# A change to a kernel

A Trainium2 kernel in raw Bass. Each change is traced through the code before it is run; then its result is given, and at the end why.

## The inputs

From the reference program:

~~~python
kernel_name = 'mk_gnn_preln_d4_gnn_r8_73d48a'
~~~

The reference program's inputs, by name, type and shape:

~~~text
x: float32 [6250, 64]
src: int32 [200000]
dst: int32 [200000]
edge_attr_64: float32 [200000, 64]
edge_weight: float32 [200000]
L0_gnn_W1: float32 [64, 64]
L0_gnn_b1: float32 [64]
L0_gnn_W2: float32 [64, 64]
L0_gnn_b2: float32 [64]
L0_gnn_G1: float32 [64, 64]
L0_gnn_g1: float32 [64]
L0_gnn_G2: float32 [64, 64]
L0_gnn_g2: float32 [64]
L1_gnn_W: float32 [64, 64]
L1_gnn_b: float32 [64]
L2_gnn_W: float32 [64, 64]
L2_gnn_b: float32 [64]
L3_gnn_Wl0: float32 [64, 64]
L3_gnn_bl0: float32 [64]
L3_gnn_Wr0: float32 [64, 64]
L3_gnn_Wl1: float32 [64, 64]
L3_gnn_bl1: float32 [64]
L3_gnn_Wr1: float32 [64, 64]
~~~

## The kernel

This version passes the check below. Parts that the changes do not touch are left out, as marked.

~~~python
import concourse.bass as bass
from concourse import mybir
from contextlib import ExitStack
P = 128
N_NODES, N_EDGES, D = 6250, 200000, 64
NW = -(-N_NODES // P)
NWP = NW + NW % 2
NODES = NW * P
DUMMY = NODES - 1
CH = 512
R = 8
EDGES = -(-N_EDGES // (R * P)) * R * P
TILES = EDGES // P
# ... lines 14 to 16 left out
TSTEPS = TILES + NW - 1
R0 = 4
TURNS = TSTEPS // R
BLOCKS = NW * NW
BSTEPS = TILES + BLOCKS - 1
G = 4
UNITS = BSTEPS // G
# ... lines 24 to 30 stand in the diff
MW = D + 1
EPS = 1e-5
def ds(start, size):
    return bass.DynSlice(start, size)
def wait(eng, sem, value):
    if not isinstance(value, int) or value > 0:
        eng.wait_ge(sem, value)
def gnn_kernel(nc, x, edge_t, dst_tiles, src_tiles, src_rows, dst_rows, w_rows, w1g1, w2g2, b1g1, b2g2,
               w_gcn, w_l2, w_l0, w_r0, w_l1, w_r1, b_gcn, b_l2, b_l0, b_l1, out):
    f32, bf16, i32 = mybir.dt.float32, mybir.dt.bfloat16, mybir.dt.int32
    ALU, ACT, AX = mybir.AluOpType, mybir.ActivationFunctionType, mybir.AxisListType
    ctx = ExitStack()
    with ctx:
        def sb(name, shape, dt=f32):
            return ctx.enter_context(nc.sbuf_tensor(name, shape, dt))
        def sem(name):
# ... lines 47 to 53 stand in the diff
        ACC = sb("ACC", [P, NWP, MW])
        s12 = sb("s12", [P, 2 * WIDE])
        s1v, s2v = s12[:, 0:WIDE], s12[:, WIDE:2 * WIDE]
        S1 = s1v[:, 0:NWP * D].rearrange("p (a b) -> p a b", b=D)
        S2 = s2v[:, 0:NWP * D].rearrange("p (a b) -> p a b", b=D)
        count = sb("count", [P, NWP])
        scale1 = sb("scale1", [P, NWP])
        scale2 = sb("scale2", [P, NWP])
        scale3 = sb("scale3", [P, NWP])
# ... lines 63 to 70 left out
        laid = sb("laid", [P, 3 * TSTEPS])
        skey = laid[:, 0:TSTEPS]
        sget = laid[:, TSTEPS:2 * TSTEPS].bitcast(i32)
        swgt = laid[:, 2 * TSTEPS:3 * TSTEPS]
        hilo = sb("hilo", [P, 2 * TILES])
# ... lines 76 to 82 left out
        run = skey[:, 0:TILES]
# ... lines 84 to 87 left out
        ident = sb("ident", [P, P])
        before = sb("before", [P, P])
# ... lines 90 to 96 left out
        mark = sb("mark", [32, P])
        block_at = sb("block_at", [32, P])
        parts = sb("parts", [P, ROWS // 4 * 4 + TCH])
        wst_i = sb("wst_i", [NW, 4], i32)
        wst = sb("wst", [NW, 4])
# ... lines 102 to 107 stand in the diff
        w2s = sb("w2s", [P, P])
        b1s = sb("b1s", [P, 1])
        b2s = H[:, 0:CH // D, :].rearrange("p a b -> p (a b)")
        b2t = H[:, CH // D:2 * CH // D, :].rearrange("p a b -> p (a b)")
        b2u = H[:, 2 * CH // D:3 * CH // D, :].rearrange("p a b -> p (a b)")
# ... lines 113 to 117 left out
        ring = sb("ring", [P, (UNITS - UNITS0) * G])
# ... lines 119 to 129 left out
        got = sb("got", [P, 2, R, D])
        oh = sb("oh", [P, 2, R, P])
# ... lines 132 to 137 left out
        flat = recf.rearrange("p t k -> p (t k)")
        same = flat[:, 0:BSTEPS + 1]
        sums = flat[:, BSTEPS + 1:BSTEPS + 1 + 2 * G * P].rearrange("p (r j n) -> p r j n", r=2, j=G)
        bone = flat[:, BSTEPS + 1 + 2 * G * P:BSTEPS + 1 + 4 * G * P].bitcast(bf16).rearrange(
            "p (r n j) -> p r n j", r=2, j=2 * G)
        bkey = [slot_i[:, :].bitcast(bf16).rearrange("p (u j) -> p u j", j=2 * G),
                ring[:, :].bitcast(bf16).rearrange("p (u j) -> p u j", j=2 * G)]
# ... lines 145 to 153 stand in the diff
        s_v = sem("s_v")
        s_cnt, s_tot, s_wst, s_wind, s_wsum, s_win = (sem(n) for n in ("s_cnt", "s_tot", "s_wst", "s_wind", "s_wsum", "s_win"))
        s_slot, s_stg, s_sc = sem("s_slot"), sem("s_stg"), [sem(f"s_sc{i}") for i in range(2)]
        s_xc = [sem(f"s_xc{i}") for i in range(R0)]
        s_mm1, s_h1, s_mm2, s_sl, s_msg, s_oh0, s_scat, s_acc = (sem(n) for n in (
            "s_mm1", "s_h1", "s_mm2", "s_sl", "s_msg", "s_oh0", "s_scat", "s_acc"))
        s_dp, s_do, s_dm = sem("s_dp"), sem("s_do"), sem("s_dm")
# ... lines 161 to 180 stand in the diff
        LINEARS = [1, 1, 2, 2]
        def load(eng, ap, top):
            _, values = nc.values_load_multi_w_load_instructions(
                ap, engines=[eng.engine], min_val=0, max_val=top,
                skip_runtime_bounds_check_because="counts of windows that have begun, the first of which always has, and steps at which they begin")
            return values
        def windows(eng, tab, s, n):
# ... lines 188 to 193 stand in the diff
            sp.dma_start(drow_i, dst_rows).then_inc(s_rows, 16)
            sp.dma_start(wrow, w_rows).then_inc(s_rows, 16)
            sp.dma_start(X[:, :, :], x).then_inc(s_x, 16)
            sp.dma_start(dtile_i, dst_tiles).then_inc(s_dt, 16)
            sp.dma_start(stile_i, src_tiles).then_inc(s_st, 16)
            sp.dma_start(w1s[:, :, :], w1g1.rearrange("p (h n) -> p h n", h=2)).then_inc(s_w, 16)
            sp.dma_start(b2s, b2g2).then_inc(s_w, 16)
            for to, of in [(w2s, w2g2), (b1s, b1g1)] + list(
                    zip(wns, (w_gcn, w_l2, w_l0, w_r0, w_l1, w_r1))) + list(zip(bns, (b_gcn, b_l2, b_l0, b_l1))):
                sp.dma_start(to[:, :], of).then_inc(s_w, 16)
            sp.wait_ge(s_win, 1)
            def chunk(s, u, w):
                c = less(s, w, CHUNKS - 1)
                wait(sp, s_mm1, s - R0 + 1)
                sp.dma_start(xs[:, u, :], edge_t[ds(c, 1), :, :].rearrange("a p e -> (a p) e")).then_inc(s_xc[u], 16)
# ... lines 209 to 213 left out
            for p in range(2):
                sp.wait_ge(s_sc[p], 16 * R * (TILES // R // 2))
            sp.wait_ge(s_kept, 1)
            sp.dma_start(rec[:, :, :], records.rearrange("(p t) k -> p t k", p=P)).then_inc(s_rec, 16)
            for k in range(2):
                sp.wait_ge(s_tab, k + 1)
                sp.dma_start(table.rearrange("(w p) f -> p w f", p=P), S1[:, 0:NW, :]).then_inc(s_tst, 16)
                rows = sget if k == 1 else dget
# ... lines 222 to 250 stand in the diff
            sp.dma_start(out[full * P:N_NODES, :], X[0:N_NODES - full * P, full, :]).then_inc(s_out, 16)
            sp.wait_ge(s_out, 32)
        @block.gpsimd
        def _(pool):
# ... lines 255 to 261 left out
            nc.gpsimd.memset(ident[:, :], 0.0).then_inc(s_pc, 1)
# ... lines 263 to 269 left out
            def scatter(i, p):
# ... lines 271 to 273 left out
                nc.gpsimd.tensor_copy(idx_s[:, p, :], slot_i[:, ds(t * R, R)]).then_inc(s_stg, 1)
                nc.gpsimd.tensor_copy(rec_s[:, p, :, :], rec[:, ds(t * R, R), :]).then_inc(s_stg, 1)
                pool.wait_ge(s_stg, t * 2 + 2)
                pool.sem_inc(s_begun, 1)
# ... lines 278 to 285 left out
            def gather(k, i, p):
                pool.wait_ge(s_idx[p], (i + (k * (TURNS // 2) + 1)) * 16)
                pool.sem_inc(s_begun, 1)
                for u in range(R):
                    pool.indirect_dma_start(got[:, p, u, :], None, table,
                                            bass.IndirectOffsetOnAxis(ap=idx_s[:, p, u:u + 1], axis=0)).then_inc(s_g[p], 16)
# ... lines 292 to 299 left out
        def _(act):
# ... lines 301 to 305 left out
            def silu1(s, u):
                act.wait_ge(s_mm1, s + 1)
                wait(act, s_mm2, s - 1)
                nc.scalar.activation(h1[:, u, :].rearrange("p (a b) -> p a b", a=2), ps[:, 2 * u:2 * u + 2, 0:CH // 2],
                                     ACT.Silu, bias=b1s[:, 0:1]).then_inc(s_h1, 1)
            def gate(s, u):
                act.wait_ge(s_mm2, s + 1)
                wait(act, s_msg, s - 1)
                v = ps[:, 4 + u, :].rearrange("p (q d) -> p q d", q=QT)
                nc.scalar.activation(sl[:, u, :, :], v[:, :, 0:D], ACT.Silu)
                nc.scalar.activation(th[:, u, :, :], v[:, :, D:2 * D], ACT.Tanh, scale=0.5).then_inc(s_sl, 1)
# ... lines 317 to 326 left out
            def linear(k):
                for g, pairs in enumerate(GROUPS):
                    for o in range(LINEARS[k]):
                        at_n[0] += 1
# ... lines 331 to 349 stand in the diff
                    if k < 2:
                        act.wait_ge(s_var, 3 + 2 * k)
                        sc = scale1 if k == 0 else scale2
                        nc.scalar.activation(sc[:, :], sc[:, :], ACT.Sqrt).then_inc(s_std, 1)
                if k == 0:
                    linear(0)
                    for g in range(0, BSTEPS, SPAN):
                        act.wait_ge(s_pl, g // SPAN + 1)
                        m = min(SPAN, BSTEPS - g)
# ... lines 359 to 377 stand in the diff
        @block.tensor
        def _(pe):
            pe.wait_ge(s_const, 6)
            pe.wait_ge(s_cnt, 1)
            nc.tensor.matmul(ps[:, 0, 0:NW], before[:, :], cnt[:, 0, :], start=True, stop=False)
            nc.tensor.matmul(ps[:, 0, 0:NW], ones[:, :], cex[:, 0, :], start=False, stop=True).then_inc(s_tot, 1)
            def blocks(i, p, first, last):
                pe.wait_ge(s_hp, i * 2 + (p + 1))
                for u in range(R):
                    ins = nc.tensor.matmul(ps[0:NW, 3, 0:NW], hone[:, p, 0, u, :], hone[:, p, 1, u, :], start=first and u == 0,
                                           stop=last and u == R - 1, skip_group_check=True)
                ins.then_inc(s_hm, 1)
# ... lines 390 to 398 left out
            for w in range(NW):
                ins = nc.tensor.matmul(ps[0:32, 0, 0:P], bhi[:, w, :], blo[:, w, :], start=w == 0, stop=w == NW - 1)
            ins.then_inc(s_bhm, 1)
            pe.wait_ge(s_pre, 1)
            nc.tensor.matmul(ps[0:32, 0, P:P + 1], before[0:32, 0:32], part[0:32, 0:1], start=True, stop=True).then_inc(s_prem, 1)
            for n, steps in enumerate((CSTEPS, TSTEPS, TSTEPS)):
                pe.wait_ge(s_wind, n + 1)
                nc.tensor.matmul(ps[0:1, 3, 0:NW], wst[:, 1:2], ident[0:NW, 0:NW], start=True, stop=True)
                for j in range(0, steps, 512):
                    m = min(512, steps - j)
                    last = nc.tensor.matmul(ps[0:1, 4 + j // 512, 0:m], ones[0:NW, 0:1], s2v[0:NW, TILES + j:TILES + j + m],
                                            start=True, stop=True)
                last.then_inc(s_wsum, 1)
# ... lines 412 to 414 left out
            def up(s, u):
                wait(pe, s_h1, s - 1)
                pe.wait_ge(s_xc[u], 16 * (s // R0 + 1) if isinstance(s, int) else (s - u) * (16 // R0) + 16)
                for h in range(2):
                    last = nc.tensor.matmul(ps[:, 2 * (u % 2) + h, 0:CH // 2], w1s[:, h, :],
                                            xs[:, u, :], start=True, stop=True)
                last.then_inc(s_mm1, 1)
            def mid(s, u):
# ... lines 423 to 425 left out
                for q in range(QT):
                    last = nc.tensor.matmul(ps[:, 4 + u, q * P:(q + 1) * P], h1[:, u, q * P:(q + 1) * P], w2s[:, :],
                                            start=False, stop=q == QT - 1)
                last.then_inc(s_mm2, 1)
            def scat(s, u):
# ... lines 431 to 433 left out
                for q in range(QT):
                    last = nc.tensor.matmul(ps[:, 6 + u, 0:MW], oh0[:, u, q, :], msg[:, u, q, :],
# ... lines 436 to 452 left out
            def degree(i, p, first, last):
                pe.wait_ge(s_do, i * 2 + (p + 1))
                for u in range(R):
                    ins = nc.tensor.matmul(ps[:, 7, 0:NW], ohd[:, u, :], ohw[:, u, :], start=first and u == 0,
                                           stop=last and u == R - 1, skip_group_check=True)
                ins.then_inc(s_dm, 1)
            at_n, ev_n = [0], [0]
            def linear(k):
                ws = {0: [0], 1: [1], 2: [2, 3], 3: [4, 5]}[k]
# ... lines 462 to 464 left out
                def turn(g):
                    for o in range(n_op):
                        for j, pair in enumerate(GROUPS[g]):
                            last = nc.tensor.transpose(ps[:, 2 * (g % 2) + o, j * P:(j + 1) * P],
                                                       srcs[o][:, 2 * pair:2 * pair + 2, :].rearrange("p a b -> p (a b)"),
                                                       ident[:, :])
                        last.then_inc(s_tp, 1)
                turn(0)
                for g in range(len(GROUPS)):
# ... lines 474 to 479 left out
                    for j in range(len(GROUPS[g])):
                        for o in range(n_op):
                            last = nc.tensor.matmul(ps[:, 4 + g % 2, j * P:(j + 1) * P], at[:, g % 2, o, j * P:(j + 1) * P],
                                                    wns[ws[o]][:, :], start=o == 0, stop=o == n_op - 1)
                    last.then_inc(s_y, 1)
# ... lines 485 to 491 stand in the diff
                ins.then_inc(s_mm, 1)
            def layout():
                pe.wait_ge(s_cast, 1)
                for k in range(3):
                    if k == 2:
                        pe.wait_ge(s_te, 1)
                    for c in range(TCH):
                        m = min(P, TILES - c * P)
                        last = nc.tensor.transpose(ps[0:m, 4 * (k % 2) + c // 4, c % 4 * P:c % 4 * P + P],
                                                   recf[:, c * P:c * P + m, k], ident[:, :])
                    last.then_inc(s_tr, 1)
                pe.wait_ge(s_te, 3)
                pe.wait_ge(s_ex, 1)
                for j in range(0, BSTEPS, 512):
                    m = min(512, BSTEPS - j)
                    last = nc.tensor.matmul(ps[:, j // 512, 0:m], ones[0:32, :], same[0:32, j:j + m], start=True, stop=True)
                last.then_inc(s_exm, 1)
                n_ex, n_sel = 1, 0
                for steps, keys in ((BSTEPS, 2), (TSTEPS, 3)):
                    for g in range(0, steps, SPAN):
# ... lines 512 to 514 left out
                        rows = 32 if keys == 2 else NW
                        nc.tensor.matmul(ps[:, 6, 0:m], ones[0:rows, :], tmp[3][0:rows, 0:m], start=True, stop=True).then_inc(s_exm, 1)
                        for c in range(TCH):
# ... lines 518 to 520 left out
                            for k in range(keys):
                                last = nc.tensor.matmul(ps[:, k, 0:m], tt[0:r, k, c, :], sel[0:r, c % 2, 0:m],
                                                        start=c == 0, stop=c == TCH - 1, skip_group_check=True)
                            last.then_inc(s_selm, 1)
            def unit(n, v):
                pe.wait_ge(s_bo, n + 1)
                wait(pe, s_bs, n * G - G)
                for j in range(G):
                    ins = nc.tensor.matmul(ps[:, 4 + v % 2, j * P:(j + 1) * P], bone[:, v % 2, :, j], bone[:, v % 2, :, G + j],
                                           start=True, stop=True)
                ins.then_inc(s_bm, 1)
# ... lines 532 to 538 left out
            with pe.Fori(1, DEGREE_TURNS // 2, 1) as i:
                for p in range(2):
# ... lines 541 to 543 left out
                    degree(i, p, False, p == 1)
            with pe.Fori(DEGREE_TURNS // 2, TURNS // 2, 1) as i:
# ... lines 546 to 548 left out
                add_up(1, 0, p)
            with pe.Fori(1, TURNS // 2, 1) as i:
                for p in range(2):
                    add_up(1, i, p)
# ... lines 553 to 574 stand in the diff
            chain = [0]
            def link(ins):
                chain[0] += 1
                ins.then_inc(s_v, 1)
                dve.wait_ge(s_v, chain[0])
# ... lines 580 to 582 left out
            link(V.tensor_single_scalar(tmp_i, srow_i, 7, op=ALU.logical_shift_right))
# ... lines 584 to 591 left out
            def tally(key):
                n = count_n[0]
                with dve.Fori(0, NW, 1) as w:
                    V.tensor_scalar(mask, key, wcol[:, ds(w, 1)], None, ALU.is_equal, ALU.add,
                                    accum_out=cnt[:, n, ds(w, 1)]).then_inc(s_v, 1)
# ... lines 597 to 599 left out
                V.tensor_tensor_scan(cex[:, n, 1:NW], ones[:, 0:NW - 1], cnt[:, n, 0:NW - 1], 0.0,
                                     ALU.mult, ALU.add).then_inc(s_cnt, 1)
# ... lines 602 to 606 left out
            with dve.Fori(0, NW, 1) as w:
                n0 = chain[0]
                V.tensor_scalar(mask, hi_f[:, :], wcol[:, ds(w, 1)], None, ALU.is_equal).then_inc(s_v, 1)
                dve.wait_ge(s_v, w * 3 + (n0 + 1))
                V.tensor_tensor_scan(run, ones[:, 0:1].broadcast_to([P, TILES]), mask, base[:, ds(w, 1)],
                                     ALU.mult, ALU.add).then_inc(s_v, 1)
# ... lines 613 to 672 left out
            for n, (bank, shift, last) in enumerate(((2, 9, CHUNKS - 1), (2, 7, TILES - 1), (1, 7, TILES - 1))):
# ... lines 674 to 683 left out
                tab = (dwin_c, dwin_t, swin_t)[n]
                for j in range(0, steps, 512):
                    m = min(512, steps - j)
                    ins = V.tensor_single_scalar(tab[:, j:j + m], ps[0:1, 4 + j // 512, 0:m], -1.0, op=ALU.add)
# ... lines 688 to 787 left out
            def degree(i, p):
                t = i * 2 + p
                wait(dve, s_dm, t)
                wide = lambda v, n: v.rearrange("p (r a) -> p r a", a=1).broadcast_to([P, R, n])
                V.tensor_tensor(ohd, iota_q.broadcast_to([P, R, P]), wide(lo_f[:, ds(t * R, R)], P), ALU.is_equal)
                V.tensor_tensor(ohw[:, :, :], wcol[:, :].rearrange("p (a n) -> p a n", a=1).broadcast_to([P, R, NW]),
                                wide(hi_f[:, ds(t * R, R)], NW), ALU.is_equal).then_inc(s_dp, 1)
                dve.wait_ge(s_dp, t + 1)
                V.tensor_tensor(ohw[:, :, :], ohw[:, :, :], wide(wgt[:, ds(t * R, R)], NW), ALU.mult).then_inc(s_do, 1)
# ... lines 797 to 825 left out
            def layout():
                dve.wait_ge(s_rec, 16)
                for k in range(2):
                    ins = V.tensor_copy(recf[:, :, k:k + 1], rec[:, :, k:k + 1])
# ... lines 830 to 845 left out
                for j in range(0, BSTEPS, 512):
                    m = min(512, BSTEPS - j)
                    ins = V.tensor_scalar(same[:, j:j + m], ps[:, j // 512, 0:m], -1.0, 1.0, ALU.mult, ALU.add)
                link(ins)
                n_ex, n_sel = 1, 0
                t_tile, t_a, t_b, t_rows = tmp[0:4]
                a_i, b_i = t_a.bitcast(i32), t_b.bitcast(i32)
                for steps, keys in ((BSTEPS, 2), (TSTEPS, 3)):
                    for g in range(0, steps, SPAN):
# ... lines 855 to 857 left out
                        if keys == 2:
                            V.tensor_tensor(*spanned(t_rows[0:32, 0:m], block_at, g // P, m // P)).then_inc(s_ex, 1)
# ... lines 860 to 863 left out
                        else:
                            V.tensor_scalar(t_rows[0:NW, 0:m], iota[0:NW, g:g + m], wst[:, 1:2], None, ALU.is_ge).then_inc(s_ex, 1)
# ... lines 866 to 870 left out
                        for c in range(TCH):
                            wait(dve, s_selm, n_sel - 1)
                            n_sel += 1
                            V.tensor_scalar(sel[:, c % 2, 0:m], t_tile[:, 0:m], parts[:, col + c:col + c + 1], None,
                                            ALU.is_equal).then_inc(s_sel, 1)
                        if keys == 2:
# ... lines 877 to 883 left out
                            for k, window in ((0, t_b), (1, t_a)):
                                u = 0
                                while u < m // G:
                                    u0 = g // G + u
                                    tab = int(u0 >= UNITS0)
                                    n = min(m // G - u, (UNITS if tab else UNITS0) - u0)
                                    to = bkey[tab][:, u0 - tab * UNITS0:u0 - tab * UNITS0 + n, G * k:G * k + G]
                                    by = lambda v: v[:, u * G:(u + n) * G].rearrange("p (u j) -> p u j", j=G)
                                    ins = V.scalar_tensor_tensor(out=to, in0=by(window), scalar=-float(P), in1=by(ps[:, k, :]),
                                                                 op0=ALU.mult, op1=ALU.add)
                                    u += n
                            link(ins)
                            spare_i, spare = sel[:, 0, 0:m].bitcast(i32), sel[:, 1, 0:m]
                            link(V.tensor_copy(spare_i, iota[:, 0:m]))
# ... lines 898 to 911 stand in the diff
                            link(V.tensor_scalar(t_a[:, 0:m], t_a[:, 0:m], -float(P), None, ALU.mult))
                            dve.wait_ge(s_selm, n_sel)
                            V.tensor_tensor(skey[:, g:g + m], ps[:, 0, 0:m], t_a[:, 0:m], ALU.add)
                            V.tensor_copy(sget[:, g:g + m], ps[:, 1, 0:m])
                            link(V.tensor_copy(swgt[:, g:g + m], ps[:, 2, 0:m]))
                V.tensor_copy(bone_iota, iota[:, 0:P].rearrange("p (n a) -> p n a", a=1).broadcast_to([P, P, 2 * G]))
                link(V.memset(sums[:, 1, G - 1:G, :], 0.0))
            def unit_ones(n, v, tab):
                wait(dve, s_bm, n - 1)
# ... lines 921 to 1009 stand in the diff
            V.memset(scale3[:, 0:1], 0.0).then_inc(s_op, 1)
            sc1 = lambda ww, nw: scale1[:, ww].rearrange("p (w a) -> p w a", a=1).broadcast_to([P, nw, D])
            products(lambda ww, nw, y: V.tensor_tensor(S1[:, ww, :], y, sc1(ww, nw), ALU.mult))
            V.tensor_copy(ACC[:, :, 0:D], S1[:, :, :]).then_inc(s_tab, 1)
            layout()
            spread(0)
            link(V.tensor_tensor(S1[:, :, :], ACC[:, :, 0:D], bc(scale1), ALU.mult))
            link(V.tensor_tensor(S1[:, :, :], S1[:, :, :], bias(bns[0], NWP), ALU.add))
            link(V.scalar_tensor_tensor(out=X[:, :, :], in0=S1[:, :, :], scalar=0.0, in1=X[:, :, :],
                                        op0=ALU.max, op1=ALU.add))
            layernorm()
            dve.wait_ge(s_dm, DEGREE_TURNS)
# ... lines 1022 to 1025 left out
            V.tensor_copy(ACC[:, :, 0:D], S1[:, :, :]).then_inc(s_tab, 1)
            spread(1)
            V.tensor_tensor(S1[:, :, :], ACC[:, :, 0:D], bc(scale2), ALU.mult).then_inc(s_op, 1)
            dve.wait_ge(s_op, 2)
            link(V.tensor_tensor(X[:, :, :], X[:, :, :], bias(bns[1], NWP), ALU.add))
            products(lambda ww, nw, y: V.tensor_tensor(X[:, ww, :], X[:, ww, :], y, ALU.add))
            layernorm()
            link(V.tensor_scalar(scale3[:, :], count[:, :], 1.0, None, ALU.max))
            link(V.reciprocal(scale3[:, :], scale3[:, :]))
# ... lines 1035 to 1049 stand in the diff
            link(V.tensor_scalar(H[:, :, :], S2[:, :, :], 0.0, None, ALU.max))
            V.memset(mean[:, 0:1], 0.0).then_inc(s_tab, 1)
            means(1)
            link(V.tensor_tensor(X[:, :, :], X[:, :, :], bias(bns[3], NWP), ALU.add))
            products(lambda ww, nw, y: V.tensor_tensor(X[:, ww, :], X[:, ww, :], y, ALU.add))
            V.memset(mean[:, 0:1], 0.0).then_inc(s_fin, 1)
def kernel(**inputs):
# ... lines 1057 to 1068 left out
    def rows(b):
# ... lines 1070 to 1103 left out
    return run(nc, [sent], core_ids=[0]).results[0]["out_0"]
~~~

## The check

Each version is built for the chip and then run in the instruction-level simulator with its race detector on. The run must end, and the outputs must be finite and agree with the reference within bounds. A version can fail by a data race, a semaphore race, a deadlock, NaN or inf, wrong values, a read of memory that it has not written, or a refusal by the build. The simulator fills memory that was never written with NaN and refuses most reads of bytes that still belong to an earlier tile.

## Change 1, to the kernel above

~~~diff
--- before.py
+++ after.py
@@ -24,7 +24,10 @@
 UNITS0 = TILES // R // 2 * 4
 ROWS = BSTEPS // P
 SPAN = 512
+DG = NW // 4
+PIECES = [6] * 7 + [7]
 TCH = -(-TILES // P)
+SPARE = (DG + 1) * NW * P * 4
 OVER = 65536 // NW + 1
 DEGREE_TURNS = TILES // R
 WIDE = 3328
@@ -47,7 +50,7 @@
             return ctx.enter_context(nc.semaphore(name))
         records = nc.dram_tensor("records", (EDGES, 4), i32).ap()
         table = nc.dram_tensor("table", (NODES, D), f32).ap()
-        dense = nc.dram_tensor("dense", ((NW + 2) * P * NW, P), f32).ap()
+        dense = nc.dram_tensor("dense", (SPARE + (2 * G + 1) * P * 4, P), f32).ap()
         places = nc.dram_tensor("places", (1, BSTEPS), i32).ap()
         X = sb("X", [P, NWP, D])
         H = sb("H", [P, NWP, D])
@@ -102,6 +105,7 @@
         wbeg = [sb(f"wbeg{i}", [1, NW], i32) for i in range(2)]
         dwin_c = sb("dwin_c", [1, CSTEPS], i32)
         place_s = dwin_c[:, 0:6 * G]
+        place_p = dwin_c[:, 6 * G:12 * G]
         dwin_t = sb("dwin_t", [1, TSTEPS], i32)
         swin_t = sb("swin_t", [1, TSTEPS], i32)
         w1s = sb("w1s", [P, 2, P])
@@ -145,9 +149,8 @@
         tt = s12[:, 0:3 * TCH * P].rearrange("p (k c e) -> p k c e", k=3, c=TCH)
         sel = s12[:, 3 * TCH * P:3 * TCH * P + 2 * SPAN].rearrange("p (r n) -> p r n", r=2)
         tmp = [H[:, SPAN // D * i:SPAN // D * (i + 1), :].rearrange("p a b -> p (a b)") for i in range(6)]
-        HALF = NW // 2 + 1
-        strips = [(flat[:, 0:HALF * P], flat[:, HALF * P:NW * P]),
-                  (laid[:, 0:HALF * P], hilo[:, 0:(NW - HALF) * P])]
+        pieces = [flat[:, 0:6 * SPAN], flat[:, 6 * SPAN:12 * SPAN], hilo[:, 0:6 * SPAN], laid[:, 0:7 * SPAN]]
+        agg_t = ring[0:D, 2 * SPAN:3 * SPAN]
         ps = ctx.enter_context(nc.psum_tensor("ps", [P, 8, 512], f32))
         s_w, s_x, s_dt, s_st, s_rows = sem("s_w"), sem("s_x"), sem("s_dt"), sem("s_st"), sem("s_rows")
         s_const, s_pc = sem("s_const"), sem("s_pc")
@@ -161,20 +164,20 @@
         s_rec = sem("s_rec")
         s_idx, s_g = ([sem(f"{n}{i}") for i in range(2)] for n in ("s_idx", "s_g"))
         s_oh, s_mm, s_add = sem("s_oh"), sem("s_mm"), [sem(f"s_add{i}") for i in range(R)]
-        s_wt = sem("s_wt")
         s_key, s_lay, s_lay2, s_kept = sem("s_key"), sem("s_lay"), sem("s_lay2"), sem("s_kept")
         s_hp, s_hm, s_bh, s_bhm, s_pre, s_prem = (sem(n) for n in ("s_hp", "s_hm", "s_bh", "s_bhm", "s_pre", "s_prem"))
         s_cast, s_tr, s_te, s_ex, s_exm, s_sel, s_selm = (sem(n) for n in (
             "s_cast", "s_tr", "s_te", "s_ex", "s_exm", "s_sel", "s_selm"))
-        s_pl, s_pld, s_pls = sem("s_pl"), [sem(f"s_pld{i}") for i in range(2)], sem("s_pls")
+        s_pl, s_pld, s_pls, s_ppls, s_gw = sem("s_pl"), [sem(f"s_pld{i}") for i in range(2)], sem("s_pls"), sem("s_ppls"), sem("s_gw")
         s_bo, s_bm, s_bs, s_bw = sem("s_bo"), sem("s_bm"), sem("s_bs"), [sem(f"s_bw{i}") for i in range(2)]
-        s_strip, s_pd, s_pe = [sem(f"s_strip{i}") for i in range(2)], sem("s_pd"), sem("s_pe")
-        s_fetched = sem("s_fetched")
+        s_piece, s_pd, s_gs, s_gt, s_gb = [sem(f"s_piece{i}") for i in range(4)], sem("s_pd"), sem("s_gs"), sem("s_gt"), sem("s_gb")
+        s_fetched, s_turned = sem("s_fetched"), sem("s_turned")
         s_begun, s_placed = sem("s_begun"), sem("s_placed")
         s_var, s_std = sem("s_var"), sem("s_std")
         s_op, s_tp, s_at, s_y, s_ev = sem("s_op"), sem("s_tp"), sem("s_at"), sem("s_y"), sem("s_ev")
         s_tab, s_tst, s_fin, s_out = sem("s_tab"), sem("s_tst"), sem("s_fin"), sem("s_out")
         block = ctx.enter_context(nc.Block())
+        FETCHES = DEGREE_TURNS // 2 + TURNS // 2 + 1
         N_WEIGHTS = 4 + 6 + 4
         PASSES = 4
         GROUPS = [list(range(g, min(g + 4, NWP // 2))) for g in range(0, NWP // 2, 4)]
@@ -188,6 +191,18 @@
             return load(eng, tab[0:1, ds(s, n)], NW - 1)
         def less(a, b, top):
             return nc.s_assert_within(a - b, 0, top, skip_runtime_bounds_check_because="each step goes to a window or to a tile, and window w begins w steps or more after the first")
+        def fetch(eng, to, s, n, count):
+            eng.dma_start(to[0:1, 0:count * G], places[0:1, ds(n * G, count * G)]).then_inc(s, 16)
+        def fetched(eng, s, m):
+            eng.wait_ge(s, m * 16 + 16)
+            eng.sem_inc(s_fetched, 1)
+        def write(eng, table_s, n, v, parity, half):
+            slot = (v + parity) % 2
+            at_rows = load(eng, table_s[0:1, v * G + 2 * half:v * G + 2 * half + 2], SPARE + 2 * G - 1)
+            eng.wait_ge(s_bs, n * G + (2 * half + 2))
+            for j in range(2):
+                eng.dma_start(dense[ds(at_rows[j], P * 4), :].rearrange("(p s) n -> p (s n)", p=P)[:, 0:P],
+                              sums[:, slot, 2 * half + j, :]).then_inc(s_bw[slot], 16)
         @block.sync
         def _(sp):
             sp.dma_start(srow_i, src_rows).then_inc(s_rows, 16)
@@ -222,29 +237,64 @@
                 def stage(i, p):
                     wait(sp, s_mm, k * TURNS + i * 2 + p - 1)
                     sp.dma_start(idx_s[:, p, :], rows[:, ds((i * 2 + p) * R, R)]).then_inc(s_idx[p], 16)
-                for p in range(2):
-                    stage(0, p)
-                with sp.Fori(1, TURNS // 2, 1) as i:
+                def turn(i, units, number, last=False):
+                    if units:
+                        first, count = units
+                        fetch(sp, place_p, s_ppls, first, count)
+                    stage(i, 1)
+                    if units:
+                        fetched(sp, s_ppls, number)
+                        for v in range(count // 2):
+                            write(sp, place_p, first + v, v, 1, 1)
+                    if not last:
+                        stage(i + 1, 0)
+                    if units:
+                        for v in range(count // 2, count):
+                            write(sp, place_p, first + v, v, 1, 1)
+                stage(0, 0)
+                stage(0, 1)
+                stage(1, 0)
+                last = DEGREE_TURNS // 2
+                if k == 0:
                     for p in range(2):
-                        stage(i, p)
+                        sp.wait_ge(s_pld[p], 16 * ((-(-BSTEPS // SPAN) + 1 - p) // 2))
+                    fetch(sp, place_p, s_ppls, 0, 1)
+                    sp.wait_ge(s_ppls, 16)
+                    write(sp, place_p, 0, 0, 0, 1)
+                    with sp.Fori(1, last, 1) as i:
+                        turn(i, (i * 4 - 3, 4), i)
+                    stage(last, 1)
+                    fetch(sp, place_p, s_ppls, UNITS0 - 3, 2)
+                    sp.wait_ge(s_ppls, 16 * (last + 1))
+                    for v in range(2):
+                        write(sp, place_p, UNITS0 - 3 + v, v, 1, 1)
+                    stage(last + 1, 0)
+                    for i in range(last + 1, TURNS // 2):
+                        turn(i, None, 0, i == TURNS // 2 - 1)
+                else:
+                    with sp.Fori(1, TURNS // 2 - 1, 1) as i:
+                        turn(i, (i * 6 + (UNITS0 - 7), 6), i + last)
+                    turn(TURNS // 2 - 1, (UNITS - 7, 6), TURNS // 2 - 1 + last, True)
+                    fetch(sp, place_p, s_ppls, UNITS - 1, 1)
+                    sp.wait_ge(s_ppls, 16 * FETCHES)
+                    write(sp, place_p, UNITS - 1, 0, 1, 1)
             for r in range(2):
                 sp.wait_ge(s_bw[r], 16 * G * (UNITS // 2))
             sp.wait_ge(s_tab, 3)
-            def strip(kk, w, r):
-                if not isinstance(w, int) or w > 1:
-                    sp.wait_ge(s_pd, w + (NW * kk - 1))
-                elif kk:
-                    sp.wait_ge(s_pd, NW - w)
-                rows = dense[ds(w * (P * NW), P * NW), :].rearrange("(p s) n -> p (s n)", p=P)
-                sp.dma_start(strips[r][0], rows[:, 0:HALF * P]).then_inc(s_strip[r], 16)
-                sp.dma_start(strips[r][1], rows[:, HALF * P:NW * P]).then_inc(s_strip[r], 16)
+            def group(kk, g, n):
+                for q, size in enumerate(PIECES):
+                    m = n * 8 + q
+                    wait(sp, s_pd, m - 3)
+                    rows = dense[ds(g * (NW * P * 4) + 6 * q * P * 4, size * P * 4), :].rearrange("(s p w) n -> p s (w n)", p=P, w=4)
+                    cols = SPAN if isinstance(g, int) is False or g < DG else P
+                    sp.dma_start(pieces[q % 4][:, 0:size * cols].rearrange("p (s n) -> p s n", s=size),
+                                 rows[:, :, 0:cols]).then_inc(s_piece[q % 4], 16)
             for kk in range(2):
-                strip(kk, 0, 0)
-                strip(kk, 1, 1)
-                strip(kk, 2, 0)
-                with sp.Fori(1, NW // 2, 1) as i:
-                    strip(kk, i * 2 + 1, 1)
-                    strip(kk, i * 2 + 2, 0)
+                first = kk * (DG + 1)
+                group(kk, 0, first)
+                with sp.Fori(1, DG, 1) as g:
+                    group(kk, g, g + first)
+                group(kk, DG, DG + first)
             sp.wait_ge(s_fin, 1)
             full = N_NODES // P
             sp.dma_start(out[0:full * P, :].rearrange("(w p) f -> p w f", p=P), X[:, 0:full, :]).then_inc(s_out, 16)
@@ -331,19 +381,12 @@
                         act.wait_ge(s_tp, at_n[0])
                         n = len(pairs) * P
                         nc.scalar.activation(at[:, g % 2, o, 0:n], ps[:, 2 * (g % 2) + o, 0:n], ACT.Copy).then_inc(s_at, 1)
-            def write(n, q):
-                slot = n % 2 if isinstance(n, int) else (q // G + 1) % 2
-                at_rows = load(act, place_s[0:1, q:q + G], (NW + 1) * P * NW - 1)
-                act.wait_ge(s_bs, n * G + G)
-                for j in range(G):
-                    act.dma_start(dense[ds(at_rows[j], P * NW), :].rearrange("(p s) n -> p (s n)", p=P)[:, 0:P],
-                                  sums[:, slot, j, :]).then_inc(s_bw[slot], 16)
-            def writes(n, count, m):
-                act.dma_start(place_s[0:1, 0:count * G], places[0:1, ds(n * G - G, count * G)]).then_inc(s_pls, 16)
-                act.wait_ge(s_pls, m * 16 + 16)
+            def weigh(i, p):
+                act.wait_ge(s_g[p], i * (16 * R) + 16 * R * (TURNS // 2 + 1))
                 act.sem_inc(s_fetched, 1)
-                for v in range(count):
-                    write(n - 1 + v, v * G)
+                for u in range(R):
+                    ins = nc.scalar.activation(got[:, p, u, :], got[:, p, u, :], ACT.Copy, scale=swgt[:, ds((i * 2 + p) * R + u, 1)])
+                ins.then_inc(s_gw, 1)
             for k in range(PASSES):
                 if k < 3:
                     std(2 + 2 * k if k < 2 else 6)
@@ -359,19 +402,35 @@
                         act.dma_start(places[0:1, g:g + m], tmp[4 + g // SPAN % 2][0:1, 0:m].bitcast(i32)).then_inc(s_pld[g // SPAN % 2], 16)
                     for p in range(2):
                         act.wait_ge(s_pld[p], 16 * ((-(-BSTEPS // SPAN) + 1 - p) // 2))
-                    act.dma_start(place_s[0:1, G:4 * G], places[0:1, 0:3 * G]).then_inc(s_pls, 16)
+                    last = DEGREE_TURNS // 2
+                    fetch(act, place_s, s_pls, 0, 1)
                     act.wait_ge(s_pls, 16)
-                    for v in range(3):
-                        write(v, (v + 1) * G)
-                    with act.Fori(1, DEGREE_TURNS // 2, 1) as i:
-                        writes(i * 4, 4, i)
+                    write(act, place_s, 0, 0, 0, 0)
+                    with act.Fori(1, last, 1) as i:
+                        fetch(act, place_s, s_pls, i * 4 - 3, 4)
+                        fetched(act, s_pls, i)
+                        for v in range(4):
+                            write(act, place_s, i * 4 - 3 + v, v, 1, 0)
+                    fetch(act, place_s, s_pls, UNITS0 - 3, 2)
+                    act.wait_ge(s_pls, 16 * (last + 1))
+                    for v in range(2):
+                        write(act, place_s, UNITS0 - 3 + v, v, 1, 0)
                 elif k == 1:
+                    for p in range(2):
+                        weigh(0, p)
                     with act.Fori(1, TURNS // 2, 1) as i:
-                        writes(i * 6 + (UNITS0 - 6), 6, i + (DEGREE_TURNS // 2 - 1))
-                    last = DEGREE_TURNS // 2 + TURNS // 2 - 1
-                    act.dma_start(place_s[0:1, 0:G], places[0:1, BSTEPS - G:BSTEPS]).then_inc(s_pls, 16)
-                    act.wait_ge(s_pls, last * 16 + 16)
-                    write(UNITS - 1, 0)
+                        n = i * 6 + (UNITS0 - 7)
+                        fetch(act, place_s, s_pls, n, 6)
+                        weigh(i, 0)
+                        fetched(act, s_pls, i + last)
+                        for v in range(3):
+                            write(act, place_s, n + v, v, 1, 0)
+                        weigh(i, 1)
+                        for v in range(3, 6):
+                            write(act, place_s, n + v, v, 1, 0)
+                    fetch(act, place_s, s_pls, UNITS - 1, 1)
+                    act.wait_ge(s_pls, 16 * FETCHES)
+                    write(act, place_s, UNITS - 1, 0, 1, 0)
                     linear(k)
                 else:
                     linear(k)
@@ -485,7 +544,10 @@
                 ev_n[0] += len(GROUPS)
             def add_up(k, i, p):
                 pe.wait_ge(s_oh, i * 2 + (k * TURNS + p + 1))
-                pe.wait_ge(s_g[p], i * (16 * R) + 16 * R * (k * (TURNS // 2) + 1))
+                if k == 0:
+                    pe.wait_ge(s_g[p], i * (16 * R) + 16 * R)
+                else:
+                    pe.wait_ge(s_gw, i * 2 + (p + 1))
                 for u in range(R):
                     ins = nc.tensor.matmul(ps[:, 2 * p + u // 4, D * (u % 4):D * (u % 4 + 1)], oh[:, p, u, :], got[:, p, u, :],
                                            start=True, stop=True)
@@ -553,22 +615,29 @@
                     for v in range(3):
                         unit(i * 6 + (UNITS0 - 6 + 3 * p + v), p + v)
             linear(1)
-            def strip(kk, w, r, m):
-                pe.wait_ge(s_strip[r], m * 32 + 32 * (kk * (NW // 2 + 1 - r) + 1))
-                wait(pe, s_pe, w + (NW * kk - 1))
-                for v in range(NW):
-                    of = strips[r][v // HALF]
-                    v0 = v % HALF * P
-                    ins = nc.tensor.matmul(ps[:, 6 + r, 0:D], of[:, v0:v0 + P], H[:, v, :], start=v == 0, stop=v == NW - 1)
-                ins.then_inc(s_pd, 1)
+            def group(kk, g, n):
+                cols = SPAN if not isinstance(g, int) or g < DG else P
+                for q, size in enumerate(PIECES):
+                    pe.wait_ge(s_piece[q % 4], n * 32 + (16 * (q // 4) + 16))
+                    if q == 0:
+                        wait(pe, s_gs, n)
+                    for v in range(size):
+                        ins = nc.tensor.matmul(ps[0:D, 6, 0:cols], H[:, 6 * q + v, :], pieces[q % 4][:, v * cols:(v + 1) * cols],
+                                               start=q + v == 0, stop=6 * q + v == NW - 1, skip_group_check=True)
+                    ins.then_inc(s_pd, 1)
+                pe.wait_ge(s_gs, n + 1)
+                wait(pe, s_gb, n)
+                pe.sem_inc(s_turned, 1)
+                for j in range(cols // P):
+                    ins = nc.tensor.transpose(ps[:, 7, j * D:(j + 1) * D], agg_t[:, j * P:(j + 1) * P], ident[0:D, 0:D])
+                ins.then_inc(s_gt, 1)
             for kk in range(2):
                 pe.wait_ge(s_tab, 3 + kk)
-                strip(kk, 0, 0, 0)
-                strip(kk, 1, 1, 0)
-                strip(kk, 2, 0, 1)
-                with pe.Fori(1, NW // 2, 1) as i:
-                    strip(kk, i * 2 + 1, 1, i)
-                    strip(kk, i * 2 + 2, 0, i + 1)
+                first = kk * (DG + 1)
+                group(kk, 0, first)
+                with pe.Fori(1, DG, 1) as g:
+                    group(kk, g, g + first)
+                group(kk, DG, DG + first)
                 linear(2 + kk)
         @block.vector
         def _(dve):
@@ -898,14 +967,20 @@
                             link(V.tensor_single_scalar(spare_i, spare_i, 2 * G - 1, op=ALU.bitwise_and))
                             link(V.tensor_copy(spare, spare_i))
                             place = tmp[4 + g // SPAN % 2]
-                            link(V.scalar_tensor_tensor(out=t_a[:, 0:m], in0=t_a[:, 0:m], scalar=float(P * NW), in1=t_b[:, 0:m],
+                            four_i, four = t_rows[:, 0:m].bitcast(i32), t_tile[:, 0:m]
+                            link(V.tensor_copy(four_i, t_a[:, 0:m]))
+                            link(V.tensor_single_scalar(four_i, four_i, 2, op=ALU.logical_shift_right))
+                            link(V.tensor_copy(four, four_i))
+                            link(V.scalar_tensor_tensor(out=t_a[:, 0:m], in0=four, scalar=float(4 * P * NW - 4), in1=t_a[:, 0:m],
                                                         op0=ALU.mult, op1=ALU.add))
-                            link(V.scalar_tensor_tensor(out=t_a[:, 0:m], in0=t_a[:, 0:m], scalar=-float(NW * P * NW), in1=spare,
+                            link(V.scalar_tensor_tensor(out=t_a[:, 0:m], in0=t_b[:, 0:m], scalar=float(4 * P), in1=t_a[:, 0:m],
+                                                        op0=ALU.mult, op1=ALU.add))
+                            link(V.scalar_tensor_tensor(out=t_a[:, 0:m], in0=t_a[:, 0:m], scalar=-float(SPARE), in1=spare,
                                                         op0=ALU.add, op1=ALU.subtract))
                             link(V.tensor_tensor(t_rows[:, 0:m], same[:, g + 1:g + 1 + m], t_a[:, 0:m], ALU.mult))
                             link(V.tensor_tensor(t_a[:, 0:m], t_a[:, 0:m], t_rows[:, 0:m], ALU.subtract))
                             wait(dve, s_pld[g // SPAN % 2], g // SPAN // 2 * 16)
-                            V.scalar_tensor_tensor(out=place[:, 0:m].bitcast(i32), in0=t_a[:, 0:m], scalar=float(NW * P * NW),
+                            V.scalar_tensor_tensor(out=place[:, 0:m].bitcast(i32), in0=t_a[:, 0:m], scalar=float(SPARE),
                                                    in1=spare, op0=ALU.add, op1=ALU.add).then_inc(s_pl, 1)
                             dve.wait_ge(s_pl, g // SPAN + 1)
                         else:
@@ -921,89 +996,84 @@
                 V.tensor_tensor(bone[:, v % 2, :, :], bone_iota,
                                 bkey[tab][:, ds(n - tab * UNITS0, 1), :].broadcast_to([P, P, 2 * G]),
                                 ALU.is_equal).then_inc(s_bo, 1)
-            def unit_add(n, v):
+            def unit_wait(n, v):
                 dve.wait_ge(s_bm, n + 1)
                 if isinstance(n, int):
                     wait(dve, s_bw[v % 2], n // 2 * (16 * G))
                 else:
                     dve.wait_ge(s_bw[v % 2], (n - (v % 2)) * (8 * G))
-                for j in range(G):
-                    wait(dve, s_bs, n * G + j)
-                    prev = sums[:, v % 2, j - 1, :] if j else sums[:, (v + 1) % 2, G - 1, :]
-                    V.scalar_tensor_tensor(out=sums[:, v % 2, j, :], in0=prev, scalar=same[:, ds(n * G + j, 1)],
-                                           in1=ps[:, 4 + v % 2, j * P:(j + 1) * P], op0=ALU.mult, op1=ALU.add).then_inc(s_bs, 1)
-            def unit(n, v, tab):
-                unit_ones(n, v, tab)
-                if not isinstance(n, int) or n:
-                    unit_add(n - 1, v + 1)
+            def unit_step(n, v, j):
+                wait(dve, s_bs, n * G + j)
+                prev = sums[:, v % 2, j - 1, :] if j else sums[:, (v + 1) % 2, G - 1, :]
+                V.scalar_tensor_tensor(out=sums[:, v % 2, j, :], in0=prev, scalar=same[:, ds(n * G + j, 1)],
+                                       in1=ps[:, 4 + v % 2, j * P:(j + 1) * P], op0=ALU.mult, op1=ALU.add).then_inc(s_bs, 1)
             def spread(k):
-                tab = swin_t if k == 1 else dwin_t
+                tab_of = swin_t if k == 1 else dwin_t
                 key = skey if k == 1 else dkey
                 def onehot(i, p):
                     t = i * 2 + p
                     wait(dve, s_mm, k * TURNS + i * 2 + p - 1)
                     wide = lambda v: v.rearrange("p (r a) -> p r a", a=1).broadcast_to([P, R, P])
-                    ins = V.tensor_tensor(oh[:, p, :, :], iota_q.broadcast_to([P, R, P]), wide(key[:, ds(t * R, R)]),
-                                          ALU.is_equal)
-                    if k == 1:
-                        ins.then_inc(s_wt, 1)
-                        dve.wait_ge(s_wt, t + 1)
-                        ins = V.tensor_tensor(oh[:, p, :, :], oh[:, p, :, :], wide(swgt[:, ds(t * R, R)]), ALU.mult)
-                    ins.then_inc(s_oh, 1)
-                def add(i, p):
+                    V.tensor_tensor(oh[:, p, :, :], iota_q.broadcast_to([P, R, P]), wide(key[:, ds(t * R, R)]),
+                                    ALU.is_equal).then_inc(s_oh, 1)
+                def add(i, p, n=None, units=(), tab=0):
                     t = i * 2 + p
                     turn = i * 2 + (k * TURNS + p + 1)
                     if not isinstance(i, int):
                         turn = dve.snap(turn)
-                    w = windows(dve, tab, t * R, R)
+                    w = windows(dve, tab_of, t * R, R)
                     dve.wait_ge(s_mm, turn)
+                    share = -(-R // len(units)) if units else R
                     for u in range(R):
+                        v = u // share
+                        if units and u % share == 0:
+                            unit_ones(n + v, units[v], tab)
+                            if not isinstance(n, int) or n + v:
+                                unit_wait(n + v - 1, units[v] + 1)
                         wait(dve, s_add[u - 1], turn if u else turn - 1)
                         to = ACC[:, ds(w[u], 1), 0:D].rearrange("p a b -> p (a b)")
                         V.tensor_tensor(to, to, ps[:, 2 * p + u // 4, D * (u % 4):D * (u % 4 + 1)], ALU.add).then_inc(s_add[u], 1)
+                        if units and (not isinstance(n, int) or n + v):
+                            unit_step(n + v - 1, units[v] + 1, u % share)
+                            last = u == R - 1 or u % share == share - 1
+                            for j in range(u % share + 1, G if last else 0):
+                                unit_step(n + v - 1, units[v] + 1, j)
                 onehot(0, 0)
                 onehot(0, 1)
                 if k == 0:
-                    unit(0, 0, 0)
+                    add(0, 0, 0, (0, 1))
                     degree(0, 0)
-                    unit(1, 1, 0)
-                add(0, 0)
-                if k == 0:
-                    unit(2, 0, 0)
-                    unit(3, 1, 0)
-                    degree(0, 1)
                     with dve.Fori(1, DEGREE_TURNS // 2, 1) as i:
-                        n = i * 4
                         onehot(i, 0)
-                        unit(n, 0, 0)
-                        add(i - 1, 1)
-                        unit(n + 1, 1, 0)
+                        add(i - 1, 1, i * 4 - 2, (0, 1))
+                        degree(i - 1, 1)
+                        onehot(i, 1)
+                        add(i, 0, i * 4, (0, 1))
                         degree(i, 0)
-                        onehot(i, 1)
-                        unit(n + 2, 0, 0)
-                        add(i, 0)
-                        unit(n + 3, 1, 0)
-                        degree(i, 1)
-                    with dve.Fori(DEGREE_TURNS // 2, TURNS // 2, 1) as i:
+                    last = DEGREE_TURNS // 2
+                    onehot(last, 0)
+                    add(last - 1, 1, last * 4 - 2, (0, 1))
+                    degree(last - 1, 1)
+                    onehot(last, 1)
+                    add(last, 0)
+                    with dve.Fori(last + 1, TURNS // 2, 1) as i:
                         onehot(i, 0)
                         add(i - 1, 1)
                         onehot(i, 1)
                         add(i, 0)
+                    add(TURNS // 2 - 1, 1)
                 else:
+                    add(0, 0)
                     with dve.Fori(1, TURNS // 2, 1) as i:
                         n = i * 6 + (UNITS0 - 6)
                         onehot(i, 0)
-                        unit(n, 0, 1)
-                        add(i - 1, 1)
-                        unit(n + 1, 1, 1)
-                        unit(n + 2, 0, 1)
+                        add(i - 1, 1, n, (0, 1, 2), 1)
                         onehot(i, 1)
-                        unit(n + 3, 1, 1)
-                        add(i, 0)
-                        unit(n + 4, 0, 1)
-                        unit(n + 5, 1, 1)
-                    unit_add(UNITS - 1, UNITS - 1)
-                add(TURNS // 2 - 1, 1)
+                        add(i, 0, n + 3, (3, 4, 5), 1)
+                    add(TURNS // 2 - 1, 1)
+                    unit_wait(UNITS - 1, 1)
+                    for j in range(G):
+                        unit_step(UNITS - 1, 1, j)
                 dve.wait_ge(s_add[R - 1], (k + 1) * TURNS)
             link(V.tensor_scalar(scale3[:, :], count[:, :], 1.0, None, ALU.add))
             degrees(scale1, scale3[:, :])
@@ -1035,15 +1105,21 @@
             V.memset(S1[:, NW:NWP, :], 0.0).then_inc(s_tab, 1)
             dve.wait_ge(s_tab, 3)
             def means(kk):
-                def window(w, r):
-                    dve.wait_ge(s_pd, w + (NW * kk + 1))
-                    V.tensor_scalar(S1[:, ds(w, 1), :].rearrange("p a b -> p (a b)"), ps[:, 6 + r, 0:D], scale3[:, ds(w, 1)],
-                                    None, ALU.mult).then_inc(s_pe, 1)
-                window(0, 0)
-                with dve.Fori(0, NW // 2, 1) as i:
-                    window(i * 2 + 1, 1)
-                    window(i * 2 + 2, 0)
-                dve.wait_ge(s_pe, NW * (kk + 1))
+                def group(g, n):
+                    ws = 4 if not isinstance(g, int) or g < DG else 1
+                    dve.wait_ge(s_pd, n * 8 + 8)
+                    wait(dve, s_gt, n)
+                    V.tensor_copy(agg_t[:, 0:ws * P], ps[0:D, 6, 0:ws * P]).then_inc(s_gs, 1)
+                    dve.wait_ge(s_gt, n + 1)
+                    V.tensor_tensor(S1[:, ds(g * 4, ws), :], ps[:, 7, 0:ws * D].rearrange("p (w d) -> p w d", d=D),
+                                    scale3[:, ds(g * 4, ws)].rearrange("p (w a) -> p w a", a=1).broadcast_to([P, ws, D]),
+                                    ALU.mult).then_inc(s_gb, 1)
+                first = kk * (DG + 1)
+                group(0, first)
+                with dve.Fori(1, DG, 1) as g:
+                    group(g, g + first)
+                group(DG, DG + first)
+                dve.wait_ge(s_gb, first + DG + 1)
                 V.memset(mean[:, 0:1], 0.0).then_inc(s_op, 1)
             means(0)
             products(lambda ww, nw, y: V.tensor_tensor(S2[:, ww, :], y, bias(bns[2], nw), ALU.add))
~~~

### Trace

1. Hunks in order.
- Constants: `DG`, `PIECES`, `SPARE` added.
- `dense` resized to `SPARE + (2*G+1)*P*4` rows.
- `place_p` placed in `dwin_c[24:48]`.
- `strips` become four `pieces` in `flat`, `hilo`, `laid`; `agg_t` sits in `ring`.
- Semaphores: `s_wt`, `s_strip`, `s_pe` go; `s_ppls`, `s_gw`, `s_piece`, `s_gs`, `s_gt`, `s_gb`, `s_turned` come.
- `fetch`, `fetched`, `write` are shared; SP writes half 1 of each unit, ACT half 0.
- SP: `turn` interleaves staging and writes; `group` loads pieces.
- ACT: `weigh` scales `got` by `swgt`.
- PE: `add_up` waits `s_gw`; `group` uses banks 6 and 7.
- DVE: new place arithmetic, units woven into `add`, `means` by groups.

2. Constants. NW=49, NWP=50, TILES=1568, TSTEPS=1616, TURNS=202, BSTEPS=3968, UNITS=992, UNITS0=392, DEGREE_TURNS=196, DG=12, and PIECES sums to 49. SPARE = 13·49·128·4 = 326144, so `dense` has 330752 rows.

3. Do the place rows match between writer and reader? The place is `four*(4*P*NW-4) + t_a + 512*t_b`, that is g·25088 + 512·t_b + (t_a mod 4). The write uses `"(p s) n -> p (s n)"` with p=128 over 512 rows and columns 0:P, so it touches rows at + 4p. The reader's `"(s p w) n -> p s (w n)"` reads row 512s + 4p + w. These agree, and group 12 reads only w=0. The largest value is below 2^24, so fp32 is exact.

4. Where do unfinished sums go? When `same[step+1]` is 1, t_a is cancelled and the place becomes SPARE + spare, with spare = step & 7 from `2 * G - 1`. The load bound `SPARE + 2 * G - 1` confirms the spares are single rows 0 to 7 apart, not whole 512-row blocks. The old slots had a row pitch of NW=49, so rows spare + 49p were disjoint for eight spares. The pitch is now 4: spare j covers SPARE+j+4p and spare j+4 covers SPARE+j+4+4p. For j=0 those are rows 0,4,...,508 and rows 4,8,...,512, so 127 rows are common. Even units use spares 0 to 3 and odd units use 4 to 7.

5. Are unit n's and unit n+1's writes ordered? `write` waits only `s_bs >= n*G + 2*half + 2`, then issues. The DVE step for n+1 passes `unit_wait`, which waits `s_bw[(n+1)%2]` at n-1's count, not n's. Example: unit 6 (spares 0 to 3, slot 0) and unit 7 (4 to 7, slot 1). Unit 7's sums wait on `s_bw[1]` for units 1, 3 and 5. Nothing waits for `s_bw[0]` to include unit 6 before unit 7's DMA starts; only unit 8 waits for that. Steps with the same j land on the same queue, ACT for j=0,1 and SP for j=2,3. The Trainium skill's DMA page says two DMAs on one queue or engine are not ordered in their writes, and only the completion semaphore orders them.

6. Does the overlap happen with the data? A spare write needs `same[step+1]` = 1. Of 3968 steps there are at most 2401 block ends, so about 1567 steps are spares, spread through all units. Two spares four steps apart must then be common. The spare rows are never read for results, so values are unharmed, but this is still two unordered writes to the same DRAM bytes.

7. Fetch counts. ACT: one, then i=1..97, then one with `16 * (last + 1)` = 16·99; k=1 waits 16·(i+99); the last waits 16·FETCHES with FETCHES = 98+101+1 = 200. i=100 covers units 985 to 990 and 991 ends it. SP's numbers are the same. These agree.

8. Slot parity. Unit 4i-3 is odd with parity 1 and v=0, giving slot 1; 6i+385 is odd too; 991 gives slot 1. Each unit adds 4·16 to `s_bw`, so the totals 16·4·496 match SP's final wait.

9. Deadlock in k=1? PE runs `add_up(1,i,p)` and then three units; DVE runs onehot(i,0) and then add(i-1,1) with those three. ACT weighs (i,0) before its fetched writes, whose units finish in that add. SP stages (i,1) at `s_mm` ≥ the (i-1,1) count, before its writes. No cycle shows. For k=0 the PE lines are left out in part; the visible `degree` order fits add-then-degree.

10. Weights. `weigh` waits for all gathers of slot p, scales in place, then increments `s_gw`; PE waits `i*2+p+1`, which ACT's order 0,1 meets. `swgt` as a [P,1] scale is legal on ACT.

11. Means. Bank 6 is rewritten only after `s_gs >= n`, agg_t only after `s_gt >= n`, bank 7 only after `s_gb >= n`. Piece m waits `s_pd >= m-3`, so piece m-4 is consumed. Thresholds n·32+16 and n·32+32 match two loads per buffer per group. Sizes: 3072 in `hilo` (3136), 3584 in `laid` (4848). `agg_t` in `ring` (2400 wide) ends at 1536; the last unit has read `bkey` by then. These are covered.

12. Early `place_p` overwrite of `dwin_c`: SP first waits both `s_pld` totals, which come after layout and so after the edge phase. That closes it for the printed readers.

13. Weighing. The one fault is the spare-row pitch: adjacent units' spare writes overlap in `dense` with no wait between them. It depends on the checker counting same-queue DMA writes as unordered, which the skill supports; eight previously disjoint spares suggest the same need. The forecast is a data race in DRAM in the first block units of spread(0).

Verdict before the run: it fails with a data race (chance of passing: 27 in 100).

### Result

The version failed with a data race.

~~~text
RaceCondition: Single-core race (core 0)
WRITE(dense) without proper synchronization with prior op WRITE(dense) that updates s_bw0 to 32, but this WRITE only waited on s_bw0 >= 0. Both are SDMA packets (numbered per (queue, engine) ring, over the whole run, in the order their producers registered them): prior is packets on HWDGE queue of Activation (qActDynamicHW) engines 0,1,2,3,4,5,6,7,8,9,10,11,12,13,14,15 (#10 on engine 0); current is packets on HWDGE queue of Activation (qActDynamicHW) engines 0,1,2,3,4,5,6,7,8,9,10,11,12,13,14,15 (#13 on engine 0): the two DMAs spray these bytes over their engines differently (or the simulator  [cut]
Prior Instruction I-1466 : ACT DMACopy out=[dt.float32@dense_set:R[Activation_tmp_1464][[512, 128], [1, 128]], R64[Activation_bcreg1_lo:Activation_bcreg1_hi]] in=[dt.float32@rec_set+4097:[[6272, 128], [1, 128]], R64[Activation_bcreg1_lo:Activation_bcreg1_hi]] queue=qActDynamicHW mode=Copy oob_is_err=True cce_op=AluOpType.bypass single_packet=False ant_dge_precooked=True  update:S[s_bw0]+=16
Current Instruction I-1504 : ACT DMACopy out=[dt.float32@dense_set:R[Activation_tmp_1502][[512, 128], [1, 128]], R64[Activation_bcreg1_lo:Activation_bcreg1_hi]] in=[dt.float32@rec_set+4609:[[6272, 128], [1, 128]], R64[Activation_bcreg1_lo:Activation_bcreg1_hi]] queue=qActDynamicHW mode=Copy oob_is_err=True cce_op=AluOpType.bypass single_packet=False ant_dge_precooked=True  update:S[s_bw1]+=16
  Fi
~~~

## Trying a fix

Steps 4 and 5 found it. Sources `rec_set+4097` and `+4609` are `sums` slot 0 and slot 1, j=1: units 0 and 1, likely spares 1 and 5. `s_bw0 >= 0` shows that a wait on `s_bw0` is missing; the message is cut. Give each spare its own P * 4 rows, for which `dense` has room.

~~~diff
--- before.py
+++ after.py
@@ -199,5 +199,5 @@
         def write(eng, table_s, n, v, parity, half):
             slot = (v + parity) % 2
-            at_rows = load(eng, table_s[0:1, v * G + 2 * half:v * G + 2 * half + 2], SPARE + 2 * G - 1)
+            at_rows = load(eng, table_s[0:1, v * G + 2 * half:v * G + 2 * half + 2], SPARE + (2 * G - 1) * P * 4)
             eng.wait_ge(s_bs, n * G + (2 * half + 2))
             for j in range(2):
@@ -967,4 +967,5 @@
                             link(V.tensor_single_scalar(spare_i, spare_i, 2 * G - 1, op=ALU.bitwise_and))
                             link(V.tensor_copy(spare, spare_i))
+                            link(V.tensor_scalar(spare, spare, float(4 * P), None, ALU.mult))
                             place = tmp[4 + g // SPAN % 2]
                             four_i, four = t_rows[:, 0:m].bitcast(i32), t_tile[:, 0:m]
~~~

Spare places become SPARE + 512·j for j from 0 to 7, so the eight write sets are disjoint. The last ends at SPARE + 4096, inside the SPARE + 4608 rows of `dense`. A spare is reused two units later, after the `s_bw` wait of its slot. All integers stay below 2^24, and the extra `link` is counted by `chain`. The risk is a second fault that the early race hid, in the weighing, the staging or the means. Chance of passing: 77 in 100.

The patched version passed the check.

The pass confirms that giving each spare its own block removes the reported race. It does not show which rows collided: "likely spares 1 and 5" rests on the printed arithmetic. The patched version was not run on a chip. The patch cures the fault by separating the destinations. It adds no wait between the units' writes and gives up no overlap between units and no part of the change, and the room in `dense` was already there.

## Why change 1 failed

The rule that decides is on the Trainium skill's DMA page: nothing orders DMAs across the 16 engines, and only a completion semaphore orders two writes. A shared row comes from partition p in one DMA and p-1 in the other, which can belong to different engines.

Before the change no such wait was needed, because a pitch of 49 rows kept the eight interleaved spares apart.

On a chip the writes really are unordered, but `group` reads only rows below 326144 = `SPARE`, so no result would change.

The trace in hindsight. Steps 4 and 5 decided it. Step 12 is wrong in one detail: the `s_pld` totals come from the `BSTEPS` pass inside `layout`, before its `TSTEPS` pass, and not after `layout`; they still need `layout` to have begun, which is all its conclusion uses. Step 6 says "must" where its count does not force it: about 1567 spare steps of 3968 are fewer than half, so the count alone does not put two of them four steps apart. The reported pair, read with the printed arithmetic, shows that this does occur. That pair is on ACT's queue, as step 5 said for j=0,1. The result settles step 13's doubt: one queue did not count as an order here, and the first reason that the cut message gives is that the two DMAs spray these bytes over their engines differently. Step 9 rested partly on left-out PE lines for the k=0 pass; the patched version, which shares that code, ended its run without deadlock.

To carry over. When a change alters the row pitch of a strided DMA write, recompute whether dummy destinations that were kept apart by the old pitch still interleave without overlap, and which completion wait orders each pair that does not.
